# A change to a kernel

A Trainium2 kernel in Tile. Each change is traced through the code before it is run; then its result is given, and at the end why.

## The inputs

From the reference program:

~~~python
kernel_name = 'mk_conv_preact_d2_conv_nhwc64_970ad4'
~~~

The reference program's inputs, by name, type and shape:

~~~text
x: float32 [1, 512, 512, 64]
L0_conv_src_mask: int32 [1, 512]
L0_conv_norm_scale: float32 [64]
L0_conv_norm_bias: float32 [64]
L0_conv_Wl: float32 [64, 128]
L0_conv_bl: float32 [128]
L0_conv_Wr: float32 [64, 128]
L0_conv_br: float32 [128]
L0_conv_Wlg: float32 [64, 128]
L0_conv_blg: float32 [128]
L0_conv_Wrg: float32 [64, 128]
L0_conv_brg: float32 [128]
L0_conv_Wog: float32 [64, 128]
L0_conv_bog: float32 [128]
L0_conv_out_norm_scale: float32 [128]
L0_conv_out_norm_bias: float32 [128]
L0_conv_Wo: float32 [128, 64]
L0_conv_bo: float32 [64]
L1_conv_src_mask: int32 [1, 512]
L1_conv_norm_scale: float32 [64]
L1_conv_norm_bias: float32 [64]
L1_conv_Wl: float32 [64, 128]
L1_conv_bl: float32 [128]
L1_conv_Wr: float32 [64, 128]
L1_conv_br: float32 [128]
L1_conv_Wlg: float32 [64, 128]
L1_conv_blg: float32 [128]
L1_conv_Wrg: float32 [64, 128]
L1_conv_brg: float32 [128]
L1_conv_Wog: float32 [64, 128]
L1_conv_bog: float32 [128]
L1_conv_out_norm_scale: float32 [128]
L1_conv_out_norm_bias: float32 [128]
L1_conv_Wo: float32 [128, 64]
L1_conv_bo: float32 [64]
~~~

## The kernel

This version passes the check below. Parts that the changes do not touch are left out, as marked.

~~~python
from contextlib import ExitStack
import concourse.bass as bass
import concourse.tile as tile
from concourse import mybir
from concourse._compat import with_exitstack
from concourse.masks import make_identity
F32 = mybir.dt.float32
I32 = mybir.dt.int32
AF = mybir.ActivationFunctionType
ALU = mybir.AluOpType
AX = mybir.AxisListType
PSUM = bass.MemoryType.PSUM
DRAM = bass.MemoryType.DRAM
P = 128
WIN = 4
NEAR = 2 * WIN + 1
S = 64
R4 = 4
JC = 128
JW = 24
JU = 8
NU = JC // JU
SUB = 4
LATE = 4
STEP = P - 2 * WIN
AW = S + 3 * WIN
HB = 8
HA = 8
NA = 4
NB = 32
GN_EPS = 1e-5
LN_EPS = 1e-6
_NAMES = [
# ... lines 34 to 36 left out
def col(v: bass.AP) -> bass.AP:
    return v.rearrange("(p o) -> p o", o=1)
def row(v: bass.AP) -> bass.AP:
    return v.rearrange("(o n) -> o n", o=1)
def mid(v: bass.AP, n: int) -> bass.AP:
    p, c = v.shape
    return v.unsqueeze(1).broadcast_to([p, n, c])
def last(v: bass.AP, n: int) -> bass.AP:
    p, c = v.shape
    return v.unsqueeze(2).broadcast_to([p, c, n])
class Chunk:
    def __init__(self, c: int, n: int):
        per = n // JC
        whole = (n // STEP) * per
        self.c, self.odd = c, c % 2
        self.b, cc = divmod(c, per) if c < whole else (n // STEP, 0)
        self.row = STEP * self.b
        self.tail = c == whole
        rows = n - self.row
        self.place = (JC - JW) * self.odd
        if self.tail:
            self.groups = [(self.row, JC * q) for q in range(P // rows)]
            spans = [(q * rows // R4, WIN // R4, rows // R4) for q in range(P // rows)]
        else:
            self.groups = [(self.row + 32 * r, JC * cc) for r in range(4)]
            spans = [(0, WIN // R4 if self.b else 0, (P - WIN) // R4)]
        self.rows = rows if self.tail else P
        self.wide = R4 * sum(hi - lo for _, lo, hi in spans)
        self.at = self.place + (JC - self.wide) * self.odd
        subs = [(k + self.odd) % SUB for k in range(SUB)]
        self.subs = subs
        self.steps = [(s, g) for s in subs for g in range(4)]
        if self.odd:
            self.steps[-4:] = [(0, g) for g in (3, 2, 0, 1)]
        self.units, col = [], self.at
        for q, (base, lo, hi) in enumerate(spans):
            i = lo
            while i < hi:
                ni = 1 if col % JU or i + 1 == hi else 2
                self.units.append((col, ni, base + i, R4 * i, q if self.tail else cc))
                col += ni * R4
                i += ni
        first = self.place + (JC - JW if not self.odd else 0)
        def turn(u):
            if self.tail:
                return 0
            if not self.odd:
                return 0 if u[1] == 1 else 1 if u[0] >= first else 2
            return 3 if JC <= u[0] < JC + JU else 0
        self.units.sort(key=lambda u: (turn(u), u[0]))
# ... lines 87 to 93 left out
):
    nc = tc.nc
    _, L, _, D = x.shape
    H = layers[0]["Wl"].shape[1]
    x, out = x[0], out[0]
    G = D // 2
    chunks = [Chunk(c, L) for c in range(L // STEP * (L // JC) + 1)]
    n_blocks = chunks[-1].b + 1
    const = ctx.enter_context(tc.tile_pool(name="const", bufs=1))
    sm = ctx.enter_context(tc.tile_pool(name="sm", bufs=2))
    dram = ctx.enter_context(tc.tile_pool(name="dram", bufs=1, space=DRAM))
    ps2 = ctx.enter_context(tc.tile_pool(name="ps2", bufs=2, space=PSUM))
    first = ctx.enter_context(ExitStack())
    ps = first.enter_context(tc.tile_pool(name="ps", bufs=3, space=PSUM))
    psa = first.enter_context(tc.tile_pool(name="psa", bufs=1, space=PSUM))
    mid_x = dram.tile([L, L, D], F32, name="mid_x")
    left_of = dram.tile([n_blocks, P, H * AW], F32, name="left_of")
    ident = const.tile([P, P], F32, name="ident")
    make_identity(nc, ident)
    same = const.tile([P, D], F32, name="same")
    nc.vector.tensor_tensor(same, ident[:, :D], ident[:, D:], ALU.add)
    pair = const.tile([P, G], F32, name="pair")
# ... lines 116 to 119 left out
    def one_bank():
        return ps.tile([P, 512], F32, tag="ps", name="bank")
    def two_banks():
        return ps2.tile([P, 1024], F32, tag="ps2", name="banks")
    def rsqrt(o: bass.AP, v: bass.AP, vec=nc.vector, e=nc.vector):
        p, n = v.shape
        t, u = (
            sm.tile([P, 3 * NB], F32, tag=f"rsqrt{i}", name="rsqrt", bufs=1)[:p, :n]
# ... lines 128 to 142 left out
    PARTS = (
# ... lines 144 to 147 left out
    def views(pack: bass.AP) -> dict:
        r, at = {}, 0
        for nm, n in PARTS:
            r[nm] = pack[:, at : at + n]
            at += n
        return r
    def runs(n0: int, n1: int):
        n = n0
        while n < n1:
            r, k = divmod(n, NEAR)
            m = min(NEAR - k, n1 - n)
            yield n - n0, r, k, m
            n += m
    def strided(v: bass.AP, at: int, *dims) -> bass.AP:
        return bass.AP(tensor=v.tensor, offset=v.offset + at, ap=[list(d) for d in dims])
    def fetch_layer(i: int, w: dict, tmp) -> dict:
        def new(nm: str, shape: list, dt=F32):
            f[nm] = tmp.tile(shape, dt, name=f"{nm}_{i}")
            return f[nm]
# ... lines 167 to 193 left out
    def solve_layer(i: int, f: dict, r: dict, tmp, half: bass.AP):
        raw, brow = f["raw"], f["brow"]
        nc.vector.tensor_scalar(brow, brow, 1.0 / D, None, ALU.mult)
        hb = tmp.tile([P, P], F32, tag="hb", name=f"hb{i}")
        nc.vector.tensor_scalar(hb, half, f["nb"], None, ALU.mult)
        aug = tmp.tile([P, 5 * H], F32, tag="aug", name=f"aug{i}")
# ... lines 200 to 210 left out
        tiny = tmp.tile([H, 1], F32, tag="tiny", name=f"tiny{i}")
        nc.vector.tensor_tensor(tiny, osc, osc, ALU.mult)
        nc.vector.tensor_scalar(tiny, tiny, 1e-37, None, ALU.is_lt)
        keep_os = tmp.tile([H, 1], F32, tag="keep_os", name=f"keep_os{i}")
# ... lines 215 to 218 left out
        inv = tmp.tile([H, 1], F32, tag="inv", name=f"inv{i}")
# ... lines 220 to 224 left out
        add = r["add"].rearrange("p (t c) -> p t c", c=D)
        nc.vector.tensor_copy(add[:, 0, :], pb[:, :D])
        mf = tmp.tile([1, L], F32, tag="mf", name=f"mf{i}")
        nc.vector.tensor_copy(mf, f["mi"])
        pm = one_bank()
        mt = tmp.tile([1, L], F32, tag="mt", name=f"mt{i}")
# ... lines 231 to 243 left out
        mq = tmp.tile([P, R4], F32, tag="mqf", name=f"mqf{i}")
# ... lines 245 to 248 left out
    def shifted(i: int, r: dict, tmp):
        add = r["add"].rearrange("p (t c) -> p t c", c=D)
        if i == 0:
            bias = tmp.tile([P, G], F32, name="bias")
            nc.vector.tensor_reduce(
                bias, add[:, 0, :].rearrange("p (g t) -> p g t", t=2), AX.X, ALU.add
            )
            nc.vector.scalar_tensor_tensor(bias, bias, 0.5, total, ALU.mult, ALU.add)
            spread(shift, bias)
        op = ALU.add if i else ALU.subtract
        nc.vector.tensor_tensor(add[:, 0, :], add[:, 0, :], shift, op)
        nc.vector.tensor_copy(add[:, 1, :], add[:, 0, :])
    def spread(o: bass.AP, v: bass.AP):
        nc.vector.tensor_copy(o.rearrange("p (g t) -> p g t", t=2), last(v, 2))
    ga = const.tile([P, D], F32, name="ga")
    gb = const.tile([P, D], F32, name="gb")
    def group_affine(mean: bass.AP, var: bass.AP, pool):
        ve = pool.tile([P, D], F32, name="g_ve")
        nc.vector.tensor_scalar(ve, var, GN_EPS, None, ALU.add)
        rsqrt(ga, ve)
        nc.vector.scalar_tensor_tensor(gb, mean, -1.0, ga, ALU.mult, ALU.mult)
    def input_stats(meanwhile):
        flat = x.rearrange("h w c -> (h w) c").rearrange("(p n) c -> p n c", p=P)
        per = L * L // P
        nt = min(128, per)
        n_t = per // nt
        with tc.tile_pool(name="gnx", bufs=3) as gx, tc.tile_pool(name="gns", bufs=1) as gs:
            st = gs.tile([P, G, n_t, 6], F32, name="gn_st")
            for t in range(n_t):
                xt = gx.tile([P, nt, D], F32, name="gn_x")
                en.sync.dma_start(xt, flat[:, t * nt : (t + 1) * nt, :])
                for g in range(G):
                    en.vector.bn_stats(st[:, g, t, :], xt[:, :, 2 * g : 2 * g + 2])
                meanwhile(t)
            parts = st.rearrange("p g t (s k) -> p g (t s) k", k=3)
            nm = 2 * n_t
            mean = gs.tile([P, G], F32, name="gn_mean")
            own = gs.tile([P, G], F32, name="gn_own")
            between = gs.tile([P, G], F32, name="gn_between")
            off = gs.tile([P, G, nm], F32, name="gn_off")
            nc.vector.tensor_reduce(mean, parts[:, :, :, 1], AX.X, ALU.add)
            nc.vector.tensor_scalar(mean, mean, 1.0 / nm, None, ALU.mult)
            nc.vector.tensor_tensor(off, parts[:, :, :, 1], last(mean, nm), ALU.subtract)
            nc.vector.tensor_reduce(own, parts[:, :, :, 2], AX.X, ALU.add)
            nc.vector.tensor_tensor(off, off, off, ALU.mult)
            nc.vector.tensor_reduce(between, off, AX.X, ALU.add)
            nc.vector.scalar_tensor_tensor(own, own, 1.0 / nt, between, ALU.mult, ALU.add)
            pm = one_bank()
            nc.tensor.matmul(pm[:, :G], lhsT=all_ones, rhs=mean, start=True, stop=True)
            tot = total
            nc.vector.tensor_scalar(tot, pm[:, :G], 1.0 / P, None, ALU.mult)
            dev = gs.tile([P, G], F32, name="gn_dev")
            nc.vector.tensor_tensor(dev, mean, tot, ALU.subtract)
            nc.vector.tensor_tensor(dev, dev, dev, ALU.mult)
            nc.vector.scalar_tensor_tensor(dev, own, 1.0 / nm, dev, ALU.mult, ALU.add)
            pv = one_bank()
            nc.tensor.matmul(pv[:, :G], lhsT=all_ones, rhs=dev, start=True, stop=True)
            var = gs.tile([P, G], F32, name="gn_var")
            nc.vector.tensor_scalar(var, pv[:, :G], 1.0 / P, None, ALU.mult)
            mc = gs.tile([P, D], F32, name="gn_mc")
            vc = gs.tile([P, D], F32, name="gn_vc")
            spread(mc, tot)
            spread(vc, var)
            group_affine(mc, vc, gs)
    pack = const.tile([P, n_pack], F32, name="pack")
    spare = dram.tile([P, n_pack], F32, name="spare")
    w = views(pack)
    class InOrder:
        def __init__(self, engine):
            self.engine = engine
        def __getattr__(self, name: str):
            f = getattr(self.engine, name)
            return lambda *a, **k: tc.keep_in_program_order(f(*a, **k))
    class en:
        tensor, vector, scalar, gpsimd, sync = map(
            InOrder, (nc.tensor, nc.vector, nc.scalar, nc.gpsimd, nc.sync)
        )
    zp = ctx.enter_context(tc.tile_pool(name="zp", bufs=12))
    class Unit:
        def __init__(self, at: int, group: tuple = None, s: int = 0, r: int = 0, near=None):
            self.at, self.group, self.s, self.r, self.near = at, group, s, r, near
    def load(src: bass.AP, u: Unit):
        u.z = zp.tile([P, JU, D], F32, tag="z", name="z")
        if u.near is None:
            i, j = u.group
            en.sync.dma_start(
                u.z.rearrange("p j c -> p (j c)"),
                strided(
                    src, (i * L + j + 32 * u.s) * D, (L * D, 32), (JU * D, 4), (1, JU * D)
                ),
            )
            return
        spans = [(0, u.near, u.near + JU)]
        if u.near + JU > NEAR * R4:
            spans = [(o, u.near, u.near + R4) for o in range(0, JU, R4)]
        for o0, n0, n1 in spans:
            for o, r, k, m in runs(n0, n1):
                z = u.z[:, o0 + o : o0 + o + m, :].rearrange("q m c -> q (m c)")
                at, q0, q1 = r * (L + 1) + k - WIN, 0, P
                pieces = []
                if r == 0 and k < WIN:
                    q0, g = 1, min(m, WIN - k)
                    pieces = [(0, 0, g, 0), (0, g, m, at + g)]
                if r == R4 - 1 and k + m > WIN + 1:
                    q1, g = P - 1, max(0, WIN + 1 - k)
                    end = (P - 1) * R4 * (L + 1) + at
                    pieces = [(P - 1, 0, g, end), (P - 1, g, m, L * L - m)]
                en.sync.dma_start(
                    z[q0:q1],
                    strided(
                        src, (q0 * R4 * (L + 1) + at) * D, (R4 * (L + 1) * D, q1 - q0), (1, m * D)
                    ),
                )
                for q, g0, g1, a in pieces:
                    if g0 < g1:
                        en.sync.dma_start(
                            z[q : q + 1, g0 * D : g1 * D],
                            strided(src, a * D, (D, 1), (1, (g1 - g0) * D)),
                        )
    def affine(u: Unit, engine):
        engine.tensor_tensor(u.z, u.z, mid(ga, JU), ALU.mult)
        engine.tensor_tensor(u.z, u.z, mid(gb, JU), ALU.add)
    def inner_stats(u: Unit, st: bass.AP, k: int):
        en.vector.bn_stats(st[:, k, :], u.z[:, 2 * k : 2 * k + 2, :].rearrange("p t c -> p c t"))
    def inner_norm(u: Unit):
        z = u.z.rearrange("p (k t) c -> p k t c", t=2)
        m = u.mean.unsqueeze(3).broadcast_to([P, JU // 2, 2, D])
        en.gpsimd.tensor_tensor(z, z, m, ALU.subtract)
        en.gpsimd.tensor_tensor(u.z, u.z, last(u.rs, D), ALU.mult)
    def transposed(u: Unit):
        if u.near is None and u.at > NU:
            u.pt = [two_banks().rearrange("c (n x) -> c n x", n=2)[:, :, : JU // 2 * S]]
            halves = [u.pt[0][:, n] for n in range(2)]
        else:
            halves = [one_bank()[:, : JU // 2 * S] for n in range(2)]
            u.pt = [h.unsqueeze(1) for h in halves]
        for k in range(JU // 2):
            for n in range(2):
                part = slice(n * S, (n + 1) * S)
                o = halves[n][:, k * S : (k + 1) * S]
                if u.near is None:
                    o = halves[n].rearrange("c (i k g) -> c k i g", i=16, k=4)[:, k]
                en.tensor.transpose(
                    o, u.z[part, 2 * k : 2 * k + 2, :].rearrange("p j c -> p (j c)"),
                    ident[part, part],
                )
    def kept(u: Unit):
        if u.near is None:
            if u.r == 0:
                zT[u.at // 4] = ztp.tile([P, 4, 512], F32, tag="zT", name="zT")
            u.t = zT[u.at // 4][:, u.r]
            to = u.t.rearrange("c (n x) -> c n x", n=2)
        else:
            u.t = ztg.tile([P, 512], F32, tag="zg", name="zn")
            to = u.t.rearrange("c (k n p) -> c n k p", n=2, p=S)
        for n, pt in enumerate(u.pt):
            v = pt if u.near is None else pt.rearrange("c n (k p) -> c n k p", p=S)
            en.scalar.activation(to[:, n : n + pt.shape[1]], v, AF.Identity, bias=1.0)
        if u.near is None:
            en.sync.dma_start(later[u.at // NU][:, u.s, u.r * 512 : (u.r + 1) * 512], u.t)
    def projected(of, q: int, w: bass.AP):
        pr = two_banks().rearrange("p (e k h) -> p e k h", e=2, k=2)
        for k in range(2):
            for e in range(2):
                part = slice(e * D, (e + 1) * D)
                en.tensor.matmul(
                    pr[:, e, k, :], lhsT=of(part, 2 * q + k), rhs=w[part], start=True, stop=True
                )
        return pr
    class Right:
        def __init__(self, n: int, g: int, at: int):
            self.n, self.g, self.at = n, g, at
    def right(u: Right, q: int, w: dict):
        t = zT[u.n].rearrange("c r (i k g) -> c k g (r i)", k=4, g=4)
        pr = projected(lambda part, k: t[part, k, u.g], q, w["right"])
        pr = pr.rearrange("p e k h -> p (e k) h")
        sg = wk.tile([P, 4, H], F32, tag="sg", name="sg", bufs=2)
        en.scalar.activation(sg, pr[:, :, H:], AF.Sigmoid)
        en.vector.tensor_tensor(
            RO[:, :, u.at + 4 * q : u.at + 4 * q + 4, :],
            pr[:, :, :H].rearrange("p j (h t) -> p h j t", t=2),
            sg.rearrange("p j (h t) -> p h j t", t=2), ALU.mult,
        )
    def left(u: Unit, q: int, w: dict):
        n0 = u.near + 4 * q
        pr = projected(
            lambda part, k: u.t[part].rearrange("c (k p) -> c k p", p=P)[:, k], q, w["left"]
        )
        sg = wk.tile([P, 4, H], F32, tag="sg", name="sg", bufs=2)
        en.scalar.activation(sg, pr.rearrange("p e k h -> p (e k) h")[:, :, H:], AF.Sigmoid)
        sg = sg.rearrange("p (e k) h -> p e k h", e=2)
        near = w["near"][:, n0 : n0 + 4].rearrange("p (k e) -> p e k", e=2).unsqueeze(3)
        en.gpsimd.tensor_tensor(sg, sg, near.broadcast_to([P, 2, 2, H]), ALU.mult)
        side = RO[:, :, JC + 32 : JC + 32 + NEAR * R4 // 2 * 2, :].rearrange("p h j t -> p h (j t)")
        side = side.rearrange("p h (t n) -> p h t n", t=2)
        for e in range(2):
            en.vector.tensor_tensor(
                side[:, :, :, n0 + e : n0 + 4 : 2].rearrange("p h t k -> p k h t"),
                pr[:, e, :, :H].rearrange("p k (h t) -> p k h t", t=2),
                sg[:, e].rearrange("p k (h t) -> p k h t", t=2), ALU.mult,
            )
        for r in range(R4):
            if not n0 < NEAR * (r + 1) <= n0 + 4:
                continue
            for q0, nq, row, a in spots:
                for t in range(2):
                    en.sync.dma_start(
                        strided(
                            left_of, ((row + r) * H + t) * AW + a + r,
                            (R4 * H * AW + R4, nq), (2 * AW, H // 2), (1, NEAR),
                        ),
                        side[q0 : q0 + nq, :, t, NEAR * r : NEAR * (r + 1)],
                    )
    spots = []
    for b in range(n_blocks - 1):
        for e in range(2):
            spots.append(((STEP * b + e * S) // R4, S // R4, b * P + e * S, WIN * e))
    tail = chunks[-1]
    for q in range(len(tail.groups)):
        spots.append((
            tail.row // R4, tail.rows // R4, tail.b * P + q * tail.rows,
            q * tail.rows % S // tail.rows * (tail.rows + WIN),
        ))
    def take_left(c: int, h: int) -> bass.AP:
        A = lp.tile([P, HA, AW], F32, tag="A", name="A")
        en.sync.dma_start(
            A.rearrange("p h a -> p (h a)"),
            left_of[chunks[c].b][:, h * HA * AW : (h + 1) * HA * AW],
        )
        return A
    def mix(c: Chunk, A: bass.AP, h0: int):
        W = c.wide
        m1 = W // 2 if c.tail else S
        m0 = W // 2 if c.tail else W - S + 2 * WIN
        v = m0 + m1 - W
        n = HB if HB * m0 <= 512 else HB // 2
        todo = []
        for h1 in range(h0, h0 + HB, n):
            pb = two_banks()
            ph = [
                pb[:, e * 512 : e * 512 + n * m].rearrange("j (h w) -> j h w", w=m)
                for e, m in enumerate((m0, m1))
            ]
            for h in range(n):
                for e in range(2):
                    part, o = slice(e * S, (e + 1) * S), ph[e][:, h]
                    a = A[part, h1 % HA + h]
                    if c.tail:
                        rhs = a[:, : 2 * (c.rows + WIN)].rearrange("p (q x) -> p q x", q=2)
                        rhs = rhs[:, :, 2 * WIN : c.rows + WIN]
                        o = o.rearrange("j (q x) -> j q x", q=2)
                    else:
                        rhs = a[:, WIN : WIN + m1] if e else a[:, S + 2 * WIN - m0 : S + 2 * WIN]
                    en.tensor.matmul(
                        o, lhsT=RO[part, (h1 + h) // 2, c.place : c.place + JC, h % 2], rhs=rhs,
                        start=True, stop=True,
                    )
            o = RO[:, h1 // 2 : (h1 + n) // 2, c.at : c.at + W, :]
            x, y = (p.rearrange("j (h t) w -> j h w t", t=2) for p in ph)
            en.scalar.copy(o[:, :, :m0], x)
            en.vector.tensor_copy(o[:, :, m0:], y[:, :, v:])
            if v:
                o = o[:, :, m0 - v : m0]
                todo.append((o, o, y[:, :, :v], ALU.add))
            if n < HB:
                en.vector.tensor_tensor(*todo.pop())
        return todo
    class Out:
        def __init__(self, c: Chunk, unit: tuple):
            self.chunk = c
            self.c, self.ni, self.i4, i, self.m = unit
            row, self.j = c.groups[self.m] if c.tail else c.groups[0]
            self.row, self.n_looks = row + i, 2 * self.ni
            self.k = c.units.index(unit)
            self.last = self.k == len(c.units) - 1
    def out_stats(o: Out, st: bass.AP, k: int):
        en.vector.bn_stats(
            st[:, k, :],
            RO[:, :, o.c + 2 * k : o.c + 2 * k + 2, :].rearrange("p h j t -> p h t j"),
        )
    def solve(w: dict, ins: list, outs: list, sti, sto):
        ni, no = len(ins) * JU, R4 * sum(o.ni for o in outs)
        spans = []
        for o in outs:
            n = R4 * o.ni
            if spans and spans[-1][0] == o.m:
                n += spans.pop()[1]
            spans.append((o.m, n))
        v = sm.tile([P, 3 * NB], F32, tag="var", name="var", bufs=1)[:, : ni + no]
        r = sm.tile([P, 3 * NB], F32, tag="rs", name="rs", bufs=3)[:, : ni + no]
        if ni:
            en.vector.tensor_scalar(
                v[:, :ni].rearrange("p (k t) -> p k t", t=2), sti[:, : ni // 2, 2::3],
                1.0 / D, LN_EPS, ALU.mult, ALU.add,
            )
            for n, u in enumerate(ins):
                u.rs = r[:, n * JU : (n + 1) * JU]
        if no:
            at = 0
            for m, n in spans:
                en.vector.tensor_scalar(
                    v[:, ni + at : ni + at + n].rearrange("p (k t) -> p k t", t=2),
                    sto[:, at // 2 : (at + n) // 2, 2::3],
                    w["m2"][:, m : m + 1], LN_EPS, ALU.mult, ALU.add,
                )
                at += n
            nm = sm.tile([P, NB + R4], F32, tag="nm", name="nm")[:, :no]
            en.vector.tensor_scalar(
                nm.rearrange("p (k t) -> p k t", t=2), sto[:, : no // 2, 1::3], -1.0, None,
                ALU.mult,
            )
        rsqrt(r, v, en.vector, en.gpsimd)
        if no:
            ro = r[:, ni:]
            at = 0
            for m, n in spans:
                en.gpsimd.tensor_scalar(
                    ro[:, at : at + n], ro[:, at : at + n], w["m"][:, m : m + 1], None, ALU.mult
                )
                at += n
            en.gpsimd.tensor_tensor(nm, nm, ro, ALU.mult)
            at = 0
            for o in outs:
                n = R4 * o.ni
                o.rs, o.nm = ro[:, at : at + n], nm[:, at : at + n]
                at += n
    def norm(o: Out):
        o.on = onp.tile([P, JU, H], F32, tag="on", name="on")
        for j in range(R4 * o.ni):
            en.scalar.activation(
                o.on[:, j, :].rearrange("p (h t) -> p h t", t=2), RO[:, :, o.c + j, :],
                AF.Identity, bias=o.nm[:, j : j + 1], scale=o.rs[:, j : j + 1],
            )
    def recall(o: Out):
        t = ztg.tile([P, 512], F32, tag="zg", name="zg")
        o.t = t[:, : 256 * o.ni].rearrange("c (s x) -> c s x", s=SUB)
        en.sync.dma_start(o.t, later[o.chunk.c][:, :, o.i4 * S : (o.i4 + o.ni) * S])
    def gates(o: Out, w: dict):
        n = 256 * o.ni
        pgs = [one_bank()[:, :n] for e in range(2)]
        for k in range(4):
            for e, pg in enumerate(pgs):
                part = slice(e * D, (e + 1) * D)
                en.tensor.matmul(
                    pg.rearrange("h (k y s g) -> h k s y g", k=4, s=SUB, g=4)[:, k],
                    lhsT=w["gate"][part],
                    rhs=o.t[part].rearrange("c s (y k g) -> c k s y g", k=4, g=4)[:, k],
                    start=True, stop=True,
                )
        g = gp.tile([H, 1024], F32, tag="gate", name="gate")
        o.g = g[:, : 2 * n]
        to = o.g.rearrange("h (q e k x) -> h e q k x", q=2, e=2, k=2)
        for e, pg in enumerate(pgs):
            en.scalar.activation(
                to[:, e], pg.rearrange("h (q k x) -> h q k x", q=2, k=2), AF.Sigmoid
            )
    def turned(o: Out, w: dict, acc_to):
        ni = o.ni
        pts = [one_bank()[:, : 256 * ni] for n in range(2)]
        for i in range(R4 * ni):
            for n, pt in enumerate(pts):
                part = slice(n * S, (n + 1) * S)
                v = pt.rearrange("h (r y s) -> h y s r", r=JU, s=JU)
                en.tensor.transpose(v[:, i], o.on[part, i, :], ident[part, part])
        z = ZH[o.n % len(ZH)][:, : 512 * ni].rearrange("h (x n s) -> h n x s", n=2, s=JU)
        g = o.g.rearrange("h (x n s) -> h n x s", n=2, s=JU)
        for n, pt in enumerate(pts):
            more = {"accum_out": acc_to(n)} if acc_to else {}
            en.vector.scalar_tensor_tensor(
                z[:, n], pt.rearrange("h (x s) -> h x s", s=JU), w["ob"], g[:, n],
                ALU.add, ALU.mult, **more,
            )
    def rows_of(v: bass.AP, o: Out):
        return strided(
            v, (o.row * L + o.j) * D, (L * D, R4 * o.ni), (JU * D, JC // JU), (1, JU * D)
        )
    def fetch(src: bass.AP, o: Out, w: dict, n: int):
        o.n, o.xr = n, XR[n % len(XR)]
        en.sync.dma_start(o.xr[: o.ni * S], rows_of(src, o))
    def biased(o: Out, w: dict):
        f = o.xr[: o.ni * S].rearrange("p (j c) -> p j c", c=2 * D)
        en.gpsimd.tensor_tensor(f, f, mid(w["add"][: o.ni * S], JU // 2), ALU.add)
    def end(dst: bass.AP, o: Out, w: dict):
        ni = o.ni
        po = one_bank()
        z = ZH[o.n % len(ZH)][:, : 512 * ni].rearrange(
            "h (q t k i x) -> h q k t i x", q=2, t=2, k=2, i=ni
        )
        for r in range(JU):
            q, k, t = r // 4, r // 2 % 2, r % 2
            for i in range(ni):
                en.tensor.matmul(
                    po[i * S : (i + 1) * S, r * D : (r + 1) * D], lhsT=z[:, q, k, t, i],
                    rhs=w["Wo"], start=True, stop=True,
                )
        f = o.xr[: ni * S]
        en.vector.tensor_tensor(f, po[: ni * S], f, ALU.add)
        en.sync.dma_start(rows_of(dst, o), f)
    def sums(o: Out, first: bool, final: bool):
        n = o.ni * S
        for r in range(JU):
            v, t = o.xr[:n, r * D : (r + 1) * D], r % 2
            en.tensor.matmul(
                acc[t * D : (t + 1) * D], lhsT=v, rhs=v,
                start=first and r < 2, stop=final and r >= JU - 2,
            )
    def layer(src: bass.AP, dst: bass.AP, w: dict, stats: bool, then=None):
        n_chunks = len(chunks)
        units, rights, outs, lefts, mixes, looks, slabs = {}, {}, {}, {}, {}, {}, {}
        free = NA * [NU]
        slots = [(10, 6), (11, 6), (12, 6)], [(13, 3), (14, 3), (15, 3), (16, 7)]
        slots += tuple([(n + k, 4) for k in range(4)] for n in (17, 21))
        for ch in chunks:
            c = ch.c
            t0 = (c + 1) * NU + LATE
            for k in range(NU):
                r = k % 4
                units[c * NU + k] = Unit(c * NU + k, group=ch.groups[r], s=ch.subs[k // 4], r=r)
                s, g = ch.steps[k]
                rights[c * NU + LATE + k] = Right(
                    c * SUB + ch.subs.index(s), g, ch.place + s * 32 + g * JU
                )
            ahead_one = len(ch.units) == NU and not ch.tail
            k = t0 + 14 - ahead_one
            own = [Out(ch, u) for u in ch.units]
            for f, o in enumerate(own):
                outs[k + f] = o
            f = 0
            for n, spots_of in enumerate(slots):
                m = 4 + (ahead_one and n == 0)
                todo = [(o, k) for o in own[f : f + m] for k in range(o.n_looks)]
                f += m
                size = 5 if n == 0 and not ahead_one else None
                for at, cap in spots_of:
                    cap = cap if size is None or at == spots_of[-1][0] else size
                    looks.setdefault(t0 + at, []).extend(todo[:cap])
                    todo = todo[cap:]
                assert not todo
            step = [t0 + n for n, k in enumerate((2, 1, 2, 2, 1, 2, 1, 2, 2, 1)) for _ in range(k)]
            for n, t in enumerate(step):
                mixes.setdefault(t, []).append((c, n * HB))
            for h in range(H // HA):
                slabs.setdefault(free[-NA], []).append((c, h))
                free.append(step[(h + 1) * (HA // HB) - 1] + 1)
        for n in range(0, NEAR * R4, JU):
            t = 1 + n // JU * 2
            lefts[t] = Unit(t, near=n)
        first_t, last_t = min(outs), max(outs)
        def inputs(t: int) -> list:
            return [d[t] for d in (units, lefts) if t in d]
        loads, affines, inners = {}, {}, {}
        count = [1, 1, 2, 1, 2, 1, 1, 2, 1, 1, 1, 0, 1, 1, 0, 0]
        ahead = {}
        done = -4 - NU
        for t in range(-7 - NU, n_chunks * NU):
            for _ in range(1 if 0 <= t < NU else count[t % NU]):
                ahead[done + 7] = t
                done += 1
        for t in range(n_chunks * NU):
            for u in inputs(t):
                loads.setdefault(ahead[t] - 2, []).append(u)
                affines.setdefault(ahead[t], []).append(u)
                inners.setdefault(ahead[t] + 1, []).append((t, u))
        early = [u for t in sorted(loads) for u in loads[t] if u.near is None and u.at < 7]
        for u in early:
            load(src, u)
        yield
        A, sti, sto, then_affine, tot = {}, {}, None, [], None
        for t in range(min(loads), last_t + 3):
            if then and t == max(units) + 2:
                then()
            for u in loads.get(t, []):
                if u not in early:
                    load(src, u)
            if t + 1 in outs:
                fetch(src, outs[t + 1], w, t + 1)
            for c, h in slabs.get(t, []):
                A[c, h] = take_left(c, h)
            if t + 2 in outs:
                recall(outs[t + 2])
            looking = []
            for o, k in looks.get(t, []):
                if sto is None:
                    sto = sm.tile([P, NB // 2 + 2, 6], F32, tag="sto", name="sto"), []
                st, os = sto
                if k == 0:
                    os.append(o)
                n = sum(p.n_looks for p in os[:-1])
                looking.append((o, st[:, n : n + o.n_looks, :], k))
            for v in looking[:3]:
                out_stats(*v)
            for u in affines.pop(t, []):
                affine(u, en.vector if u.at < NU + 4 else en.gpsimd)
            if t % 4 == 0 and t > NU:
                then_affine = affines.pop(t + 1, [])
            todo = []
            for at, u in inners.get(t, []):
                key = (at + 1) // 4
                if key not in sti:
                    sti[key] = sm.tile([P, 3 * NB // 4, 6], F32, tag="sti", name="sti", bufs=3), []
                st, us = sti[key]
                n = len(us) * (JU // 2)
                u.mean = st[:, n : n + JU // 2, 1::3]
                todo += [(u, st[:, n : n + JU // 2, :], k) for k in range(JU // 2)]
                us.append(u)
            if t in rights:
                right(rights[t], 0, w)
            for v in looking[3:5]:
                out_stats(*v)
            if t in outs:
                gates(outs[t], w)
            if t in rights:
                right(rights[t], 1, w)
            if t in lefts:
                for q in range(min(JU, NEAR * R4 - lefts[t].near) // 4):
                    left(lefts[t], q, w)
            for u in inputs(t + 2):
                inner_norm(u)
            if t in outs:
                o = outs[t]
                if stats and (tot is None or o.chunk is not tot[0]):
                    tot = o.chunk, sm.tile([H, 2 * NU], F32, tag="tot", name="tot")
                    en.vector.memset(tot[1], 0.0)
                i = 2 * o.k
                turned(o, w, (lambda n: tot[1][:, i + n : i + n + 1]) if stats else None)
                if stats and o.last:
                    en.vector.tensor_reduce(
                        whole[:, o.chunk.c : o.chunk.c + 1], tot[1], AX.X, ALU.add
                    )
            for u in inputs(t + 1):
                transposed(u)
                kept(u)
            if t in outs:
                biased(outs[t], w)
            for v in looking[5:]:
                out_stats(*v)
            for v in todo:
                inner_stats(*v)
            if t - 1 in outs:
                end(dst, outs[t - 1], w)
            if stats and t - 2 in outs:
                sums(outs[t - 2], t - 2 == first_t, t - 2 == last_t)
            if t % 4 == 0:
                st, us = sti.pop((t + 4) // 4, (None, []))
                so, os = sto or (None, [])
                sto = None
                for u in then_affine:
                    affine(u, en.gpsimd)
                then_affine = []
                if us or os:
                    solve(w, us, os, st, so)
            if t + 1 in outs:
                norm(outs[t + 1])
            both = []
            for c, h0 in mixes.get(t, []):
                both += mix(chunks[c], A[c, h0 // HA], h0)
            for args in both:
                en.vector.tensor_tensor(*args)
    class Slices:
        def __init__(self, t: bass.AP):
            self.t, self.at = t.rearrange("p j h -> p (j h)"), 0
        def tile(self, shape: list, dtype, name: str, tag: str = None) -> bass.AP:
            n = shape[1] * (shape[2] if len(shape) > 2 else 1)
            v = self.t[:, self.at : self.at + n]
            self.at += n
            return v.rearrange("p (i c) -> p i c", i=shape[1]) if len(shape) > 2 else v
    def mid_stats(sm):
        sums = sm.tile([P, 2], F32, tag="t_sums", name="t_sums")
        sq = sm.tile([P, D], F32, tag="t_sq", name="t_sq")
        every = sm.tile([H, 1], F32, tag="t_all", name="t_all")
        nc.vector.tensor_reduce(every, whole, AX.X, ALU.add)
        ps_sum = one_bank()
        nc.tensor.matmul(ps_sum[:D, :1], lhsT=w["Wo"], rhs=every, start=True, stop=True)
        nc.vector.memset(sums, 0.0)
        nc.vector.tensor_copy(sums[:D, 0:1], ps_sum[:D, :1])
        for t in range(2):
            part = slice(t * D, (t + 1) * D)
            nc.vector.tensor_tensor(sq[part], acc[part], ident[part, part], ALU.mult)
        nc.vector.tensor_reduce(sums[:, 1:2], sq, AX.X, ALU.add)
        rhs = sm.tile([P, 2, D], F32, tag="t_rhs", name="t_rhs")
        for i in range(2):
            nc.vector.tensor_scalar(rhs[:, i, :], same, sums[:, i : i + 1], None, ALU.mult)
        ones = sm.tile([P, P], F32, tag="t_ones", name="t_ones")
        nc.vector.memset(ones, 1.0)
        pm = one_bank()[:, : 2 * D]
        nc.tensor.matmul(
            pm, lhsT=ones, rhs=rhs.rearrange("p i c -> p (i c)"), start=True, stop=True
        )
        ev = sm.tile([P, 2 * D], F32, tag="t_ev", name="t_ev")
        nc.vector.tensor_copy(ev, pm)
        var = sm.tile([P, D], F32, tag="t_var", name="t_var")
        nc.vector.tensor_tensor(var, ev[:, :D], ev[:, :D], ALU.mult)
        nc.vector.tensor_tensor(var, ev[:, D:], var, ALU.subtract)
        nc.vector.tensor_scalar(var, var, 0.0, None, ALU.max)
        group_affine(ev[:, :D], var, sm)
    two = layer(mid_x, out, w, False)
    one = layer(x, mid_x, w, True, lambda: next(two))
    with tc.tile_pool(name="setup", bufs=1) as tmp:
        all_ones = tmp.tile([P, P], F32, name="all_ones")
        nc.vector.memset(all_ones, 1.0)
        ones_row = tmp.tile([1, P], F32, name="ones_row")
        nc.vector.memset(ones_row, 1.0)
        shift = tmp.tile([P, D], F32, name="shift")
        total = tmp.tile([P, G], F32, name="total")
        half = tmp.tile([P, P], F32, name="half")
# ... lines 854 to 856 left out
        nothing = tmp.tile([P, H * AW // 2], F32, name="nothing")
        nc.gpsimd.memset(nothing, 0.0)
        got = [fetch_layer(i, v, tmp) for i, v in enumerate(layers)]
        later_pack = tmp.tile([P, n_pack], F32, name="later_pack")
        def meanwhile(t: int):
            if t in (7, 11):
                i = int(t == 11)
                solve_layer(i, got[i], (w, views(later_pack))[i], tmp, half)
        input_stats(meanwhile)
        next(one)
        for b in range(n_blocks):
            for i in range(2):
                en.sync.dma_start(
                    left_of[b][:, i * H * AW // 2 : (i + 1) * H * AW // 2], nothing
                )
        for i, r in enumerate((w, views(later_pack))):
            shifted(i, r, tmp)
        nc.scalar.dma_start(spare, later_pack)
    keep = ctx.enter_context(tc.tile_pool(name="keep", bufs=1))
    RO = keep.tile([P, H // 2, 2 * JC - JW, 2], F32, name="RO")
    XR = [keep.tile([P, JU * D], F32, name=f"XR{i}") for i in range(4)]
    ZH = [keep.tile([H, 1024], F32, name=f"ZH{i}") for i in range(2)]
    whole = keep.tile([H, len(chunks)], F32, name="whole")
    acc = psa.tile([P, 512], F32, name="acc")[:, :D]
    zT = {}
    later = dram.tile([len(chunks), P, SUB, 2048], F32, name="later")
    ztp = ctx.enter_context(tc.tile_pool(name="ztp", bufs=2))
    ztg = ctx.enter_context(tc.tile_pool(name="ztg", bufs=2))
    lp = ctx.enter_context(tc.tile_pool(name="lp", bufs=NA))
    wk = ctx.enter_context(tc.tile_pool(name="wk", bufs=3))
    onp = ctx.enter_context(tc.tile_pool(name="onp", bufs=1))
    gp = ctx.enter_context(tc.tile_pool(name="gp", bufs=1))
    next(one, None)
    nc.sync.dma_start(pack, spare)
    mid_stats(Slices(onp.tile([P, JU, H], F32, tag="on", name="on")))
    first.close()
    ps = ctx.enter_context(tc.tile_pool(name="ps_all", bufs=4, space=PSUM))
    next(two, None)
_INS = ["x"] + [f"L{i}_conv_{n}" for i in range(2) for n in _NAMES]
def build(arrays):
    import concourse.bacc as _bacc
    nc = _bacc.Bacc("TRN2", target_bir_lowering=False, num_devices=1)
    aps = {}
    for name in _INS:
        a = arrays[f"in_{name}_dram"]
        aps[name] = nc.dram_tensor(
            f"in_{name}_dram", a.shape, mybir.dt.from_np(a.dtype), kind="ExternalInput"
        ).ap()
    out = nc.dram_tensor("out_0_dram", aps["x"].shape, F32, kind="ExternalOutput").ap()
    layers = [{n: aps[f"L{i}_conv_{n}"] for n in _NAMES} for i in range(2)]
    with tile.TileContext(nc) as tc:
        tile_two_banded_layers(tc, aps["x"], layers, out)
    return nc
def kernel(**inputs):
    import numpy as _np
    from concourse.bass_utils import run_bass_kernel_spmd as _run
    arrays = {f"in_{n}_dram": _np.ascontiguousarray(inputs[n]) for n in _INS}
    nc = build(arrays)
    r = _run(nc, [arrays], core_ids=[0])
    return r.results[0]["out_0_dram"]
~~~

## The check

Each version is built for the chip and then run in the instruction-level simulator with its race detector on. The run must end, and the outputs must be finite and agree with the reference within bounds. A version can fail by a data race, a semaphore race, a deadlock, NaN or inf, wrong values, a read of memory that it has not written, or a refusal by the build. The simulator fills memory that was never written with NaN and refuses most reads of bytes that still belong to an earlier tile. Tile gives a tile its slot at its first write; tiles of one tag take their slots in the order in which the code first writes them, while other ready work may be reordered; a deadlock over slots is found when the kernel is built.

## Change 1, to the kernel above

~~~diff
--- before.py
+++ after.py
@@ -425,9 +425,8 @@
         sg = wk.tile([P, 4, H], F32, tag="sg", name="sg", bufs=2)
         en.scalar.activation(sg, pr[:, :, H:], AF.Sigmoid)
         en.vector.tensor_tensor(
-            RO[:, :, u.at + 4 * q : u.at + 4 * q + 4, :],
-            pr[:, :, :H].rearrange("p j (h t) -> p h j t", t=2),
-            sg.rearrange("p j (h t) -> p h j t", t=2), ALU.mult,
+            RO[:, :, u.at + 4 * q : u.at + 4 * q + 4],
+            pr[:, :, :H].rearrange("p j h -> p h j"), sg.rearrange("p j h -> p h j"), ALU.mult,
         )
     def left(u: Unit, q: int, w: dict):
         n0 = u.near + 4 * q
@@ -439,26 +438,23 @@
         sg = sg.rearrange("p (e k) h -> p e k h", e=2)
         near = w["near"][:, n0 : n0 + 4].rearrange("p (k e) -> p e k", e=2).unsqueeze(3)
         en.gpsimd.tensor_tensor(sg, sg, near.broadcast_to([P, 2, 2, H]), ALU.mult)
-        side = RO[:, :, JC + 32 : JC + 32 + NEAR * R4 // 2 * 2, :].rearrange("p h j t -> p h (j t)")
-        side = side.rearrange("p h (t n) -> p h t n", t=2)
+        side = RO[:, :, JC + 32 : JC + 32 + NEAR * R4]
         for e in range(2):
             en.vector.tensor_tensor(
-                side[:, :, :, n0 + e : n0 + 4 : 2].rearrange("p h t k -> p k h t"),
-                pr[:, e, :, :H].rearrange("p k (h t) -> p k h t", t=2),
-                sg[:, e].rearrange("p k (h t) -> p k h t", t=2), ALU.mult,
+                side[:, :, n0 + e : n0 + 4 : 2].rearrange("p h k -> p k h"), pr[:, e, :, :H],
+                sg[:, e], ALU.mult,
             )
         for r in range(R4):
             if not n0 < NEAR * (r + 1) <= n0 + 4:
                 continue
             for q0, nq, row, a in spots:
-                for t in range(2):
-                    en.sync.dma_start(
-                        strided(
-                            left_of, ((row + r) * H + t) * AW + a + r,
-                            (R4 * H * AW + R4, nq), (2 * AW, H // 2), (1, NEAR),
-                        ),
-                        side[q0 : q0 + nq, :, t, NEAR * r : NEAR * (r + 1)],
-                    )
+                en.sync.dma_start(
+                    strided(
+                        left_of, (row + r) * H * AW + a + r,
+                        (R4 * H * AW + R4, nq), (AW, H), (1, NEAR),
+                    ),
+                    side[q0 : q0 + nq, :, NEAR * r : NEAR * (r + 1)],
+                )
     spots = []
     for b in range(n_blocks - 1):
         for e in range(2):
@@ -500,11 +496,11 @@
                     else:
                         rhs = a[:, WIN : WIN + m1] if e else a[:, S + 2 * WIN - m0 : S + 2 * WIN]
                     en.tensor.matmul(
-                        o, lhsT=RO[part, (h1 + h) // 2, c.place : c.place + JC, h % 2], rhs=rhs,
+                        o, lhsT=RO[part, h1 + h, c.place : c.place + JC], rhs=rhs,
                         start=True, stop=True,
                     )
-            o = RO[:, h1 // 2 : (h1 + n) // 2, c.at : c.at + W, :]
-            x, y = (p.rearrange("j (h t) w -> j h w t", t=2) for p in ph)
+            o = RO[:, h1 : h1 + n, c.at : c.at + W]
+            x, y = ph
             en.scalar.copy(o[:, :, :m0], x)
             en.vector.tensor_copy(o[:, :, m0:], y[:, :, v:])
             if v:
@@ -519,12 +515,12 @@
             self.c, self.ni, self.i4, i, self.m = unit
             row, self.j = c.groups[self.m] if c.tail else c.groups[0]
             self.row, self.n_looks = row + i, 2 * self.ni
-            self.k = c.units.index(unit)
+            self.k, self.done = c.units.index(unit), 0
             self.last = self.k == len(c.units) - 1
     def out_stats(o: Out, st: bass.AP, k: int):
         en.vector.bn_stats(
             st[:, k, :],
-            RO[:, :, o.c + 2 * k : o.c + 2 * k + 2, :].rearrange("p h j t -> p h t j"),
+            RO[:, :, o.c + 2 * k : o.c + 2 * k + 2],
         )
     def solve(w: dict, ins: list, outs: list, sti, sto):
         ni, no = len(ins) * JU, R4 * sum(o.ni for o in outs)
@@ -572,11 +568,13 @@
                 n = R4 * o.ni
                 o.rs, o.nm = ro[:, at : at + n], nm[:, at : at + n]
                 at += n
-    def norm(o: Out):
-        o.on = onp.tile([P, JU, H], F32, tag="on", name="on")
-        for j in range(R4 * o.ni):
+    def norm(o: Out, n: int):
+        if o.done == 0:
+            o.on = onp.tile([P, JU, H], F32, tag="on", name="on")
+        for j in range(o.done, min(o.done + n, R4 * o.ni)):
+            o.done += 1
             en.scalar.activation(
-                o.on[:, j, :].rearrange("p (h t) -> p h t", t=2), RO[:, :, o.c + j, :],
+                o.on[:, j, :], RO[:, :, o.c + j],
                 AF.Identity, bias=o.nm[:, j : j + 1], scale=o.rs[:, j : j + 1],
             )
     def recall(o: Out):
@@ -735,13 +733,10 @@
                     os.append(o)
                 n = sum(p.n_looks for p in os[:-1])
                 looking.append((o, st[:, n : n + o.n_looks, :], k))
-            for v in looking[:3]:
-                out_stats(*v)
             for u in affines.pop(t, []):
                 affine(u, en.vector if u.at < NU + 4 else en.gpsimd)
             if t % 4 == 0 and t > NU:
                 then_affine = affines.pop(t + 1, [])
-            todo = []
             for at, u in inners.get(t, []):
                 key = (at + 1) // 4
                 if key not in sti:
@@ -749,41 +744,54 @@
                 st, us = sti[key]
                 n = len(us) * (JU // 2)
                 u.mean = st[:, n : n + JU // 2, 1::3]
-                todo += [(u, st[:, n : n + JU // 2, :], k) for k in range(JU // 2)]
+                for k in range(JU // 2):
+                    inner_stats(u, st[:, n : n + JU // 2, :], k)
                 us.append(u)
+            def stats_of(n: int):
+                for _ in range(min(n, len(looking))):
+                    out_stats(*looking.pop(0))
+            def mixed(n: int):
+                for c, h0 in mixes.get(t, [])[n : n + 1]:
+                    adds.extend(mix(chunks[c], A[c, h0 // HA], h0))
+            adds = []
+            out = outs.get(t)
+            if out:
+                norm(out, 2)
+                gates(out, w)
+                norm(out, 2)
+            stats_of(2)
+            mixed(0)
+            if out:
+                norm(out, JU)
+            stats_of(1)
             if t in rights:
                 right(rights[t], 0, w)
-            for v in looking[3:5]:
-                out_stats(*v)
-            if t in outs:
-                gates(outs[t], w)
+            mixed(1)
             if t in rights:
                 right(rights[t], 1, w)
+            for args in adds:
+                en.vector.tensor_tensor(*args)
             if t in lefts:
                 for q in range(min(JU, NEAR * R4 - lefts[t].near) // 4):
                     left(lefts[t], q, w)
             for u in inputs(t + 2):
                 inner_norm(u)
-            if t in outs:
-                o = outs[t]
-                if stats and (tot is None or o.chunk is not tot[0]):
-                    tot = o.chunk, sm.tile([H, 2 * NU], F32, tag="tot", name="tot")
+            if out:
+                if stats and (tot is None or out.chunk is not tot[0]):
+                    tot = out.chunk, sm.tile([H, 2 * NU], F32, tag="tot", name="tot")
                     en.vector.memset(tot[1], 0.0)
-                i = 2 * o.k
-                turned(o, w, (lambda n: tot[1][:, i + n : i + n + 1]) if stats else None)
-                if stats and o.last:
+                i = 2 * out.k
+                turned(out, w, (lambda n: tot[1][:, i + n : i + n + 1]) if stats else None)
+                if stats and out.last:
                     en.vector.tensor_reduce(
-                        whole[:, o.chunk.c : o.chunk.c + 1], tot[1], AX.X, ALU.add
+                        whole[:, out.chunk.c : out.chunk.c + 1], tot[1], AX.X, ALU.add
                     )
             for u in inputs(t + 1):
                 transposed(u)
                 kept(u)
-            if t in outs:
-                biased(outs[t], w)
-            for v in looking[5:]:
-                out_stats(*v)
-            for v in todo:
-                inner_stats(*v)
+            if out:
+                biased(out, w)
+            stats_of(NB)
             if t - 1 in outs:
                 end(dst, outs[t - 1], w)
             if stats and t - 2 in outs:
@@ -798,12 +806,7 @@
                 if us or os:
                     solve(w, us, os, st, so)
             if t + 1 in outs:
-                norm(outs[t + 1])
-            both = []
-            for c, h0 in mixes.get(t, []):
-                both += mix(chunks[c], A[c, h0 // HA], h0)
-            for args in both:
-                en.vector.tensor_tensor(*args)
+                norm(outs[t + 1], 3)
     class Slices:
         def __init__(self, t: bass.AP):
             self.t, self.at = t.rearrange("p j h -> p (j h)"), 0
@@ -873,7 +876,7 @@
             shifted(i, r, tmp)
         nc.scalar.dma_start(spare, later_pack)
     keep = ctx.enter_context(tc.tile_pool(name="keep", bufs=1))
-    RO = keep.tile([P, H // 2, 2 * JC - JW, 2], F32, name="RO")
+    RO = keep.tile([P, H, 2 * JC - JW], F32, name="RO")
     XR = [keep.tile([P, JU * D], F32, name=f"XR{i}") for i in range(4)]
     ZH = [keep.tile([H, 1024], F32, name=f"ZH{i}") for i in range(2)]
     whole = keep.tile([H, len(chunks)], F32, name="whole")
@@ -887,8 +890,8 @@
     onp = ctx.enter_context(tc.tile_pool(name="onp", bufs=1))
     gp = ctx.enter_context(tc.tile_pool(name="gp", bufs=1))
     next(one, None)
+    mid_stats(Slices(onp.tile([P, JU, H], F32, tag="on", name="on")))
     nc.sync.dma_start(pack, spare)
-    mid_stats(Slices(onp.tile([P, JU, H], F32, tag="on", name="on")))
     first.close()
     ps = ctx.enter_context(tc.tile_pool(name="ps_all", bufs=4, space=PSUM))
     next(two, None)
~~~

### Trace

**1. The hunks, in order.**
- `right`: writes `RO[:, :, u.at + 4 * q : ...]` in a head-major layout.
- `left`: `side` becomes `RO[:, :, 160:196]`, and one DMA into `left_of` replaces the two over `t`.
- `mix`: `lhsT`, `o`, `x` and `y` follow the new layout.
- `Out`: gains `done`.
- `out_stats`: reads `[P, H, 2]` from RO.
- `norm`: takes `n` and runs in parts; it touches pool tag `on` (1 buffer).
- `layer`, statistics: `inner_stats` moves earlier, and `out_stats` is drained by `stats_of`.
- `layer`, mixes: they move from the end of the trip to either side of `right(..., 0)`. The deferred adds go after `right(..., 1)`. Pool tag `ps2` (2 buffers) is involved.
- `RO` becomes `[P, H, 232]`.
- Tail: `mid_stats` now precedes the reload of `pack`.

**2. Sizes.** `step` has 2+1+2+2+1+2+1+2+2+1 = 16 entries of HB = 8 heads, so H = 128. `ident[:, :D]` and `ident[:, D:]` give D = 64. `meanwhile` acts only at t = 7 and 11, so `n_t` must be at least 12. That means L*L/128/128 ≥ 12, and L = 512 fits. Then there are 17 chunks, with `per` = 4; chunks 0–3 have b = 0, chunks 4–15 have b = 1..3, and chunk 16 is the tail. RO keeps 128 × 232 × 4 = 118784 bytes per partition.

**3. `right` and `left` shapes.** In `right`, the output is `[P,128,4]` and both inputs are `[P,4,128]` turned to `p h j`. The column order (e k) is unchanged. In `left`, `side[:, :, n0 + e : n0 + 4 : 2]` has 2 columns, turned to `[P,2,128]`, against `pr[:, e, :, :H]` of `[P,2,128]`; at n0 = 32 the slice ends at 36, inside `side`. Each instruction has one PSUM input and one SBUF input, which VectorE may take. The DMA's heads step `AW`, where the old pair used `2 * AW` plus `t * AW`, so the addresses are the same. These agree.

**4. `mix` and `out_stats` shapes.** `RO[part, h1 + h, c.place : c.place + JC]` is `[64,128]`. The old head was 2*((h1+h)//2) + h%2 with h1 even, which is h1 + h. `x, y = ph` are `[j,h,w]`, matching `o`. `bn_stats` still sees pairs with j innermost, so the even/odd split is the same column pair. No value changes here.

**5. Does a later `norm` read columns already overwritten?** Chunk 0 has t0 = 20 and 16 units, so its outs start at 33. The first is column 120, then 104, 112, 0, 8 and so on. Chunk 1's rights write 120 at t = 33, 104 at t = 34 and 112 at t = 35; chunk 2's rights write 0 at t = 36. Each write lands on the very trip of the out that needs the column. In that trip `norm(out, JU)` is written before `right(rights[t], 0, w)`, so the reads come first. Odd chunks order 108, 112, 120, 136, ..., 128 against rights on the same trips, with the same result. Looks at t0+10..t0+12 touch columns that are overwritten only later. The late looks at index 3 and above (`stats_of(NB)`) also stay ahead of their overwriting right.

**6. `on`, with one buffer.** `norm(outs[t + 1], 3)` first writes the next tile after `turned(out, ...)` of trip t has read the old one. At t+1, `done` runs 3, 5, 7, 8. For ni = 1 it runs 3, 4. The `rs` and `nm` slices are read at the start of trip t+1, ahead of the next `solve`. This is consistent.

**7. `mid_stats` before the reload.** `w["Wo"]` now holds the first layer's weights, whose `whole` is being projected. The reload follows as a tracked write after that read. It causes no harm.

**8. `ps2` slots across the moved mixes.** `two_banks()` draws from `bufs=2`. It serves `mix` (`pb`), `projected` (`pr`) and the full-width `transposed`. The question is how long each `pb` lives. In `mix` for b = 0, W = 124, m0 = 68 and 8*68 = 544 > 512, so n = 4; `todo.pop()` issues the add at once and nothing is deferred. For b ≥ 1, W = 120, m0 = 64, m1 = 64, v = 8 and 8*64 = 512, so n = 8. The line `todo.append((o, o, y[:, :, :v], ALU.add))` is then returned unissued, and its `y` lies in `pb`.

**9. First such trip: chunk 4, t0 = 5*16 + 4 = 84.** `mixes[84]` has two entries, and `rights[84]` exists (chunk 5, k = 0). The code writes, in order:
- `mixed(0)`: `pb` A is filled and copied out; its add is deferred, so A stays live.
- `right(..., 0)`: `pr` B takes the other slot and is freed after its Sigmoid and VectorE multiply.
- `mixed(1)`: `pb` C needs a slot. A is still live, so C can take only B's. C's add is deferred too.
- `right(..., 1)`: `pr` E needs a slot, and A and C hold both.
- `for args in adds: en.vector.tensor_tensor(*args)`: only here are A and C last read.

**10. Can the adds run before E is needed?** `en.vector` wraps every call in `tc.keep_in_program_order`, and the multiply in `right(..., 1)` is also `en.vector.tensor_tensor`, written before the adds. So the adds wait behind that multiply. The multiply waits for E's matmuls, and E's first matmul waits for a slot that only an add can free. That is a cycle. If slots rotate strictly instead, C itself waits for A, whose add stands after C's own `en.vector.tensor_copy`; the cycle closes one step earlier.

**11. Did the old order avoid it?** There, right 0 and right 1 freed their slots first. Then both mixes filled the two slots and the adds followed at once, with no allocation between. Trips with a single mix are also safe now: A holds one slot while B and E use the other in turn. Only the two-mix trips with v = 8 and n = 8 fail, and t = 84 is the first.

**12. Weighing.** The layout rewrite, the column timing, the `on` slot and the `pack` order hold on the printed lines. The left-out parts of `fetch_layer`, `rsqrt` and `solve_layer` allocate nothing visible from `ps2` between these lines. The slot cycle does not depend on the schedule and is met when the build allocates slots, before any value is computed. The forecast is a deadlock over `ps2`, reported by the build.

Verdict before the run: it deadlocks (chance of passing: 4 in 100).

### Result

The version deadlocked.

~~~text
DeadlockException: Deadlock detected!
Tile banks_10451 (needed by I-10452, InstMatmult from kernel.py::321) is waiting for a slot of tag 'ps2' of pool 'ps2' (bufs=2); all of that tag's slots are held by banks_10403, banks_10432.
If the tiles on a line above must be live at the same time, raise bufs= for their tag or give some of them another tag.
  line 917, in kernel: nc = build(arrays)
  line 910, in build: with tile.TileContext(nc) as tc:
~~~

## Trying a fix

Steps 8 to 10 found it. At t = 84, `banks_10403` is A, `banks_10432` is C, and `banks_10451` is E of `right(..., 1)`; both of tag `ps2`'s slots await adds written later. The adds must precede `right(rights[t], 1, w)`; no slot need be added.

~~~diff
--- before.py
+++ after.py
@@ -768,8 +768,8 @@
                 right(rights[t], 0, w)
             mixed(1)
+            for args in adds:
+                en.vector.tensor_tensor(*args)
             if t in rights:
                 right(rights[t], 1, w)
-            for args in adds:
-                en.vector.tensor_tensor(*args)
             if t in lefts:
                 for q in range(min(JU, NEAR * R4 - lefts[t].near) // 4):
~~~

B is freed before C is filled, and both adds now follow C's copies with no `ps2` allocation between, so E finds a free slot. The adds touch only columns of their own mix, away from that trip's `right` columns. PSUM use stays the same. The remaining risk is a fault that the build's early stop hid, in the split `norm`, the moved statistics or the `pack` reload; the column timing looks sound, so a pass is likely. Chance of passing: 87 in 100.

The patched version passed the check.

The run confirms that issuing the adds before the second `right` removes the slot cycle and that the whole patched version then passes; it was not run on a chip. The patch cures the fault. It gives up only placing the adds behind that `right`. By the same slot count the adds could also be issued inside `mixed`, which no run shown tried. No run tested the split `norm`, the moved statistics or the `pack` reload alone.

## Why change 1 failed

The deciding rule is `bufs=2` plus program order, both from the code: a deferred add still reads its bank, so the bank stays taken, and `keep_in_program_order` lets no add pass the multiply written before it. The earlier passing kernel also deferred adds, but both `right` calls came first and no `ps2` tile was requested between the two mixes and their adds.

On a chip. The build stops while the instructions are being ordered, so no program exists and nothing reaches a chip.

The trace in hindsight. Steps 8 to 10 decided it. The message supports step 10's main branch, a third request with both slots held, and rules out the strict-rotation alternative there, in which the second mix would have been the waiter.

Step 5 has one false phrase: "Odd chunks order 108, 112, 120, 136". That holds for chunks 1 and 3 only. From chunk 5 on, wide is 120, so `at` is 104 + 8 = 112, and the order starts 112, 120, 136. Step 8's "For b ≥ 1, W = 120" is also too wide: at L = 512 the tail has b = 4 but W = 112, so m0 = m1 = 56, v = 0 and it defers no add.

L = 512 in step 2 is an inference from `n_t`. The layout, the `norm` split and the `mid_stats` order cleared in steps 3 to 7 stand unchanged in the patched version.

To carry over. When work that fills a PSUM tile is moved between other users of the same tag, count the tiles still awaiting a deferred read at each new request, and check whether in-order calls place that read after the request.
